# A change to a kernel

A Trainium2 kernel in raw Bass for eight cores. Each change is traced through the code before it is run; then its result is given, and at the end why.

## The inputs

From the reference program:

~~~python
kernel_name = 'mk_perceiver_d1_seqx_r2_5f099f'
~~~

The reference program's inputs, by name, type and shape, before any split over the cores:

~~~text
x: float32 [32, 64, 512]
ctx_512: float32 [32, 512, 256]
L0_xattn_Wq: float32 [512, 512]
L0_xattn_bq: float32 [512]
L0_xattn_Wk: float32 [256, 512]
L0_xattn_bk: float32 [512]
L0_xattn_Wv: float32 [256, 512]
L0_xattn_bv: float32 [512]
L0_attn_Wq: float32 [512, 512]
L0_attn_bq: float32 [512]
L0_attn_gq: float32 [512]
L0_attn_betaq: float32 [512]
L0_attn_Wk: float32 [512, 512]
L0_attn_bk: float32 [512]
L0_attn_gk: float32 [512]
L0_attn_betak: float32 [512]
L0_attn_Wv: float32 [512, 512]
L0_attn_bv: float32 [512]
L0_attn_gv: float32 [512]
L0_attn_betav: float32 [512]
L0_attn_Wfq: float32 [512, 512]
L0_attn_bfq: float32 [512]
L0_attn_Wfk: float32 [512, 512]
L0_attn_bfk: float32 [512]
L0_attn_ga: float32 [512]
L0_attn_ba: float32 [512]
L0_attn_W1: float32 [512, 2048]
L0_attn_b1: float32 [2048]
L0_attn_W2: float32 [2048, 512]
L0_attn_b2: float32 [512]
L0_ffn_gate_w: float32 [512, 8]
L0_ffn_experts: float32 [8, 512, 512]
~~~

## The kernel

This version passes the check below. Parts that the changes do not touch are left out, as marked.

~~~python
import concourse.bass as bass
from concourse import mybir
from contextlib import ExitStack
CORES = 8
B, NQ, D = 32, 64, 512
BC = B // CORES
NK, KD = 512, 256
H, DH = 16, 32
MLP = 2048
E, SLOTS = 8, 8
P = 128
TOK = BC * NQ
T = TOK // P
BPT = P // NQ
DC, CC, KC = D // P, KD // P, NK // P
# ... lines 16 to 21 left out
R = T * E
# ... lines 23 to 37 left out
DENSE = E - GATHERED
U_GATHERED = U_EXP + 2 * DENSE
UNITS = U_EXP + 2 * E
# ... lines 41 to 60 left out
COL_WIDTH = len(COLS) * DC + MLP // P + DC * E
# ... lines 62 to 83 left out
    return SPLIT[:SPLIT.index(u) + 1]
def stage_slot(n):
    return n % STAGES
def in_stage(u):
    return stage_slot(SPLIT.index(u))
def second_half(j):
    return stage_slot(len(SPLIT) + j)
def build(nc, d, out):
    fp32 = mybir.dt.float32
    f32r = mybir.dt.float32r
    bf16 = mybir.dt.bfloat16
    u32 = mybir.dt.uint32
    ALU = mybir.AluOpType
    ACT = mybir.ActivationFunctionType
    AX = mybir.AxisListType.X
    PARTS = ((0, 0), (0, 1), (1, 0))
    ctx = ExitStack()
    with ctx:
        def sb(name, shape, dt=fp32):
            return ctx.enter_context(nc.sbuf_tensor(name, shape, dt))
        def sem(name):
            return ctx.enter_context(nc.semaphore(name))
        cst = sb("cst", [P, CONST_WIDTH])
        c = {n: cst[:, a:b] for n, (a, b) in CONST_COLS.items()}
        rows = sb("rows", [P, len(ROWS), D])
        row = {n: rows[:, i, :] for i, n in enumerate(ROWS)}
        cols = sb("cols", [P, COL_WIDTH])
        col = {n: cols[:, i * DC:(i + 1) * DC] for i, n in enumerate(COLS)}
        b1c = cols[:, len(COLS) * DC:len(COLS) * DC + MLP // P]
        gw = cols[:, len(COLS) * DC + MLP // P:COL_WIDTH].rearrange("p (c e) -> p c e", c=DC)
        res = sb("res", [P, T, D])
        xn = sb("xn", [P, T, D])
        bias_raw = xn[:, :, :].rearrange("p t f -> p (t f)")
        bias = sb("bias", [P, 2 * D], f32r)
        quad_of = sb("quad_of", [P, QUADS, P], f32r)
        idle = sb("idle", [P, 512], bf16)
        probs = sb("probs", [P, T, NK])
        pT = sb("pT", [P, T, KC, P])
        stage = sb("stage", [P, STAGES, UNIT])
        ring = sb("ring", [P, RING, 2, UNIT], f32r)
        xT = sb("xT", [P, 2, DC, TOK], f32r)
        G_SLOTS = 4
        gT = sb("gT", [P, G_SLOTS, 2, 2, TOK], f32r)
        oT = sb("oT", [P, 2, CC, TOK], f32r)
        qT = sb("qT", [P, 2, DC, TOK], f32r)
# ... lines 129 to 135 stand in the diff
        ctxT = area[:, HALF:2 * HALF].rearrange("p (c b k) -> p c b k", c=CC, b=BC)
        W = T * D
        at = [0]
        def place(width):
            at[0] += width
            return area[:, at[0] - width:at[0]]
        qn = place(W).rearrange("p (t f) -> p t f", t=T)
        pqT = qn.rearrange("p t f -> p (t f)").rearrange("p (c q) -> p c q", c=DC)
        kv = place(BC * DC * KVW)
        kn = kv[:, 0:W].rearrange("p (t f) -> p t f", t=T)
        kv = kv.rearrange("p (b c w) -> p b c w", b=BC, c=DC)
        sv = place(T * DC * KVW).rearrange("p (t c w) -> p t c w", t=T, c=DC)
        g32 = place(W).rearrange("p (s f q) -> p s f q", s=2, f=2)
        DENSE_PRODUCTS = DENSE * T
        KEPT = DENSE_PRODUCTS - 4
        kept = area[:, 0:KEPT * D].rearrange("p (n f) -> p n f", n=KEPT)
        held = area[:, KEPT * D:KEPT * D + PARTED * UNIT].rearrange("p (j k f) -> p j k f", j=PARTED, k=2)
        tail_at = KEPT * D + PARTED * UNIT
        wonT = area[:, tail_at:tail_at + 2 * T * P].rearrange("p (g t r) -> p g t r", g=2, t=T)
        routedT = area[:, tail_at + 2 * T * P:tail_at + 2 * T * P + DC * T * ROUTED].rearrange("p (k r) -> p k r", k=DC)
        assert tail_at + 2 * T * P + DC * T * ROUTED <= at[0]
        pk = place(W).rearrange("p (t f) -> p t f", t=T)
        y = pk
        on = place(W).rearrange("p (t f) -> p t f", t=T)
        wcode = on[:, 0, 0:T * P].rearrange("p (t s) -> p t s", t=T)
        wgate = on[:, 1, 0:T * P].rearrange("p (t s) -> p t s", t=T)
        lm = place(TOK)
        picks = lm[:, 0:T * P]
        s0kv = place(BC * DC * HC).rearrange("p (b c h) -> p b c h", b=BC, c=DC)
        aT = sb("aT", [P, CC * TOK])
        o32 = aT[:, :].rearrange("p (t c) -> p t c", t=T)
        aT = aT[:, :].rearrange("p (c q) -> p c q", c=CC)
        minus_half = sb("minus_half", [P, 1])
        amax = sb("amax", [P, T, 1])
        abias = sb("abias", [P, T])
        lsum = sb("lsum", [P, T])
        rl = sb("rl", [P, T])
        pm = sb("pm", [P, T, DC, DH])
        phi0 = sb("phi0", [P, DC])
        zero_key = sb("zero_key", [P, DC, HC])
        lneg = sb("lneg", [P, T, 2])
        lsm = sb("lsm", [P, T, 4])
        s0in = sb("s0in", [P, T, BPT * DC])
        den = sb("den", [P, T, DC, HC])
        gates_pad = sb("gates_pad", [P, DH])
        gates = gates_pad[:, 0:R]
# ... lines 182 to 191 left out
        raw_T = xn.rearrange("p t (c q) -> p t c q", c=DC)
# ... lines 193 to 201 left out
        NORMS = ["x", "x1", "q", "k", "v", "o", "y"]
        bn_all = sb("bn_all", [P, len(NORMS), T, 9])
        bn = {n: bn_all[:, i] for i, n in enumerate(NORMS)}
        mv = {n: sb("mv_" + n, [P, T, 2]) for n in NORMS}
        rstd = {n: sb("rstd_" + n, [P, T]) for n in NORMS}
        banks = ctx.enter_context(nc.psum_tensor("banks", [P, 8, 512], fp32))
        col_inv = banks[:, 1, 2 * R:3 * R]
        row_sum = banks[:, 1, 3 * R:3 * R + T]
        XT_BANKS = {"x": (2, 3), "x1": (2, 3), "o": (6, 4), "y": (6, 7)}
        XT_NTH = {"x": 0, "x1": 1, "o": 2, "y": 3}
        GATE_BANK = 0
        RAW_BANK = 1
# ... lines 214 to 233 left out
        def bank(k):
            return banks[:, k, :]
        def two_banks(k):
            return banks[:, k:k + 2, 0:2 * KVW].rearrange("p a (k w) -> p a k w", k=2)
        def split(ap, n):
            return ap.rearrange("p (a b) -> p a b", a=n)
        def bc(ap, n, shape):
            return ap.unsqueeze(n).broadcast_to(shape)
        def chunks(ap):
            return split(ap, 2)
# ... lines 244 to 265 left out
        rstd_ready = {n: sem("rstd_ready_" + n) for n in NORMS}
# ... lines 267 to 271 left out
        gs_mm, raw_mm, raw_ready, mean_ready = (sem(n) for n in ("gs_mm", "raw_mm", "raw_ready", "mean_ready"))
        xn_added, res_ready = [sem(f"xn_added{t}") for t in range(T)], sem("res_ready")
        xT_mm, xT_hi, xT_lo = sem("xT_mm"), sem("xT_hi"), sem("xT_lo")
# ... lines 275 to 279 left out
        x1_ready, x2_ready = sem("x1_ready"), sem("x2_ready")
# ... lines 281 to 289 left out
        gl_mm, gates_ready = sem("gl_mm"), sem("gates_ready")
# ... lines 291 to 318 left out
        def whole(i, j):
            if i == 0:
                return rows[:, 2 * j:2 * j + 2, :] if j < WHOLE else held[:, j - WHOLE]
            return split(stage[:, second_half(j), :], 2)
# ... lines 323 to 327 left out
        def low(eng, u):
            wait_high(eng, u)
            return eng.tensor_tensor(half(u, 1), stage[:, in_stage(u), :], half(u, 0).bitcast(fp32), ALU.subtract)
        block = ctx.enter_context(nc.Block())
        @block.sync
        def _(sp):
# ... lines 334 to 344 left out
            sp.dma_start(res[:, 0, :], d["x"][0]).then_inc(in_x[0], 16)
            sp.dma_start(res[:, 1, :], d["x"][1]).then_inc(in_x[1], 16)
# ... lines 347 to 353 left out
            for t in range(T):
                part = slice(t * HALF // T, (t + 1) * HALF // T)
                sp.dma_start(area[:, part], d["ctx"][:, part]).then_inc(in_ctx[t], 16)
                if t == 0:
                    sp.dma_start(cst[:, P:LATE], d["consts"][:, P:LATE]).then_inc(in_const, 16)
                    sp.wait_ge(xT_mm, T)
# ... lines 360 to 379 left out
            for n, (t, a, b) in enumerate(SCATTERS):
                part = slice(a * WIDTH, b * WIDTH)
                sp.wait_ge(x3_ready, n + 1)
                sp.dma_start(out[t][:, part], res[:, t, part]).then_inc(out_done, 16)
            sp.wait_ge(out_done, 16 * len(SCATTERS))
        @block.gpsimd
        def _(pool):
            count = [0]
            def edge(ins):
                ins.then_inc(pool_chain, 1)
                count[0] += 1
                return count[0]
            def rsqrt(n, t):
                pool.wait_ge(mv_ready[n], t + 1)
                pool.tensor_tensor(rstd[n][:, t:t + 1], mv[n][:, t, 1:2], minus_half[:, :], ALU.pow)\
                    .then_inc(rstd_ready[n], 1)
# ... lines 396 to 401 left out
            def quads():
                pool.wait_ge(in_const, 16)
                for q in range(QUADS):
                    pool.tensor_scalar(quad_of[:, q, :], c["ones"], c["block_mask"][:, P + q:P + q + 1], None, ALU.mult)\
                        .then_inc(quads_ready, 1)
            def add_norm(t):
                pool.wait_ge(norm_ready["x1"], t + 1)
                pool.tensor_tensor(res[:, t, :], res[:, t, :], xn[:, t, :], ALU.add).then_inc(xn_added[t], 1)
            v = edge(pool.memset(minus_half[:, :], -0.5))
# ... lines 411 to 416 left out
            pool.tensor_tensor(bk_pair[:, :, 1], col["x_bk"], bk_pair[:, :, 0].bitcast(fp32), ALU.subtract).then_inc(vec_pairs, 1)
# ... lines 418 to 425 left out
            def residual(t):
                pool.wait_ge(norm_ready["o"], t + 1)
                pool.wait_ge(xn_added[t], 1)
                pool.tensor_tensor(res[:, t, :], res[:, t, :], on[:, t, :], ALU.add).then_inc(res_ready, 1)
# ... lines 430 to 454 left out
        def _(act):
            done = [0]
            def highs(upto):
                upto = split_upto(min(upto, U_GATHERED - 1))[1:]
                for u in upto[done[0]:]:
# ... lines 460 to 462 left out
                    act.copy(half(u, 0), stage[:, in_stage(u), :]).then_inc(hi_split, 1)
                done[0] = max(done[0], len(upto))
            def high_halves(dst, t, bk, mm, nth, ready):
                act.wait_ge(mm, nth)
                for i in range(2):
                    act.copy(dst[:, 0, 2 * i:2 * i + 2, tile_cols(t)], split(bank(bk), DC)[:, 2 * i:2 * i + 2, :])\
                        .then_inc(ready, 1)
            def norm_high(n, t):
                high_halves(xT, t, XT_BANKS[n][t], xT_mm, XT_NTH[n] * T + t + 1, xT_hi)
# ... lines 472 to 475 left out
            act.copy(bk_pair[:, :, 0], col["x_bk"]).then_inc(vec_high, 1)
# ... lines 477 to 485 left out
            act.copy(aT, banks[:, XK_BANKS, 0:TOK]).then_inc(aT_ready, 1)
# ... lines 487 to 490 left out
            def probs_copy(t):
                act.wait_ge(pT_mm, t + 1)
                act.copy(pT[:, t], split(bank(2 + t), KC)).then_inc(pT_ready, 1)
# ... lines 494 to 497 left out
            def attended_high(t):
                act.wait_ge(oT_mm, t + 1)
                act.copy(oT[:, 0, :, tile_cols(t)], split(bank(2 + t)[:, 0:CC * P], CC)).then_inc(oT_hi, 1)
# ... lines 501 to 539 left out
                    ins = act.activation(halves[:, o, :], halves[:, o, :], ACT.Tanh, bias=col["bfq"][:, f:f + 1])
                ins.then_inc(tanh_q, 1)
                act.wait_ge(tanh_q, u + 1)
                act.activation(pqT[:, 2 * u:2 * u + 2, :], halves, ACT.Identity, bias=1.0).then_inc(pq_ready, 1)
            def second_blocks(t):
                act.wait_ge(kv_mm, t + 1)
                for h in range(HC):
                    act.activation(kv[:, t * BPT + 1, :, h * DH:(h + 1) * DH].rearrange("p (a k) w -> p a k w", a=2),
                                   two_banks(KV_PAIRS[t][1])[:, :, :, h * DH:(h + 1) * DH], ACT.Copy,
                                   scale=c["block_mask"][:, P + h:P + h + 1]).then_inc(kv_block, 1)
            def attended_T(t):
                act.wait_ge(xn_added[t], 1)
                act.wait_ge(xT_mm, XT_NTH["o"] * T + t + 1)
                for i in range(2):
                    act.copy(raw_T[:, t, 2 * i:2 * i + 2], split(bank(XT_BANKS["o"][t]), DC)[:, 2 * i:2 * i + 2]).then_inc(a32_ready, 1)
            queries_high(0)
            highs(12)
            keys_high(0)
            highs(13)
            queries_high(1)
            highs(11)
            probe_exp(0)
            key_features(0)
            keys_high(1)
            highs(U_W1[3])
            query_features(0)
            second_blocks(0)
            probe_exp(1)
            highs(U_W1[3] + 1)
            query_features(1)
            highs(U_W1[3] + 2)
            key_features(1)
            attended_T(0)
            second_blocks(1)
            norm_high("o", 0)
            highs(U_W1[3] + 4)
            attended_T(1)
            norm_high("o", 1)
            highs(STAGES + U_FK + 1)
            for u in range(MLP_UNITS):
                act.wait_ge(unit_mm, finished(U_W1[u]))
                if u >= 2:
                    act.wait_ge(g_ready, u - 1)
                for o in range(2):
                    f = 2 * u + o
                    ins = act.activation(g32[:, u % 2, o, :], bank(H1_BANKS[u % 4])[:, o * TOK:(o + 1) * TOK], ACT.Gelu,
# ... lines 586 to 598 stand in the diff
                wait_expert(act, e, t)
                act.copy(kept[:, n, :], bank(EXPERT_BANKS[n % len(EXPERT_BANKS)])).then_inc(kept_ready, 1)
            for n in range(KEPT):
                keep(n)
            for h, b in enumerate(GATHER_BANKS):
                act.wait_ge(gather_mm, h + 1)
                act.copy(routedT[:, 2 * h:2 * h + 2, :], split(bank(b)[:, 0:2 * T * ROUTED], 2)).then_inc(routedT_ready, 1)
            act.wait_ge(won_mm, 1)
            act.copy(wonT.rearrange("p g t r -> p (g t) r"), split(bank(WON_BANK), 2 * T)).then_inc(wonT_ready, 1)
            for g, b in enumerate(ROUTED_BANKS):
                act.wait_ge(routed_mm, g + 1)
                act.copy(routed[g], bank(b)[:, 0:(D, WIDTH)[g]]).then_inc(routed_ready, 1)
        @block.vector
        def _(dve):
            count = [0]
            def edge(ins):
                ins.then_inc(dve_chain, 1)
                count[0] += 1
                return count[0]
            def after(v):
                dve.wait_ge(dve_chain, v)
            done = [0]
            def lows(upto):
                upto = split_upto(min(upto, U_GATHERED - 1))
                for u in upto[done[0]:]:
                    if u not in POOL_UNITS:
                        low(dve, u).then_inc(lo_dve, 1)
                done[0] = max(done[0], len(upto))
            def stats(n, t, ap):
                after(edge(dve.bn_stats(bn[n][:, t, 0:6], ap)))
                dve.bn_aggr(mv[n][:, t, :], bn[n][:, t, :]).then_inc(mv_ready[n], 1)
            def norm(n, t, out_, in_):
                dve.wait_ge(rstd_ready[n], t + 1)
                dve.tensor_scalar(out_, in_, mv[n][:, t, 0:1], rstd[n][:, t:t + 1], ALU.subtract, ALU.mult)\
                    .then_inc(norm_ready[n], 1)
            def like(vector, ap):
                return split(vector, DC) if len(ap.shape) == 3 else vector
            def centre(n, t, out_, in_, gain):
                dve.wait_ge(in_rows[n], 16)
                dve.wait_ge(mv_ready[n], t + 1)
                return edge(dve.scalar_tensor_tensor(out_, in_, mv[n][:, t, 0:1], like(row[gain], in_), ALU.subtract, ALU.mult))
            def scale(n, t, out_, in_, shift, centred):
                after(centred)
                dve.wait_ge(rstd_ready[n], t + 1)
                dve.scalar_tensor_tensor(out_, in_, rstd[n][:, t:t + 1], like(row[shift], in_), ALU.mult, ALU.add)\
                    .then_inc(norm_ready[n], 1)
            def low_halves(dst, t, bk, hi, nth, ready):
                dve.wait_ge(hi, 2 * nth + 2)
                for i in range(2):
                    dve.tensor_tensor(dst[:, 1, 2 * i:2 * i + 2, tile_cols(t)], split(bank(bk), DC)[:, 2 * i:2 * i + 2, :],
                                      dst[:, 0, 2 * i:2 * i + 2, tile_cols(t)].bitcast(fp32), ALU.subtract)\
                        .then_inc(ready, 1)
            def norm_low(n, t):
                low_halves(xT, t, XT_BANKS[n][t], xT_hi, XT_NTH[n] * T + t, xT_lo)
# ... lines 653 to 655 left out
            after(edge(dve.memset(bn_all[:, :, :, 8:9], D * LN_EPS)))
            for t in range(T):
                dve.wait_ge(in_x[t], 16)
                stats("x", t, res[:, t, :])
            for t in range(T):
                norm("x", t, xn[:, t, :], res[:, t, :])
# ... lines 662 to 666 left out
            for f in range(DC):
                dve.wait_ge(qT_hi, f + 1)
                dve.scalar_tensor_tensor(qT[:, 1, f, :], q_bank(f),
                                         col["x_bq"][:, f:f + 1], qT[:, 0, f, :].bitcast(fp32),
                                         ALU.add, ALU.subtract).then_inc(qT_lo, 1)
            for t in range(T):
# ... lines 673 to 676 left out
                max_done = edge(dve.tensor_reduce(amax[:, t, 0:1], bank(6 + t), AX, ALU.max))
# ... lines 678 to 680 left out
                after(max_done)
                dve.wait_ge(s0_ready, t + 1)
                dve.scalar_tensor_tensor(abias[:, t:t + 1], amax[:, t, 0:1], s0_of[t], s0_of[t],
                                         ALU.add, ALU.subtract, reverse1=True).then_inc(abias_ready, 1)
# ... lines 685 to 688 left out
            dve.tensor_scalar(row_base[:, :], c["block_mask"][:, P + 1:P + 2], float(NQ), None, ALU.mult)
            dve.wait_ge(tanh_0, 1)
            after(edge(dve.tensor_scalar(phi0[:, :], phi0[:, :], 1.0, None, ALU.add)))
            zk_done = edge(dve.tensor_tensor(zero_key[:, :, :], bc(phi0[:, :], 2, [P, DC, HC]),
                                             bc(c["block_mask"][:, P:KVW], 1, [P, DC, HC]), ALU.mult))
            def attended_low(t):
                dve.wait_ge(oT_hi, t + 1)
                dve.tensor_tensor(oT[:, 1, :, tile_cols(t)], split(bank(2 + t)[:, 0:CC * P], CC),
                                  oT[:, 0, :, tile_cols(t)].bitcast(fp32), ALU.subtract).then_inc(oT_lo, 1)
            for i in range(2):
                dve.wait_ge(bias_high, i + 1)
                part = slice(i * D, (i + 1) * D)
                dve.scalar_tensor_tensor(bias[:, part], bias_raw[:, part], c["bias_low"], bias[:, part].bitcast(fp32),
                                         ALU.mult, ALU.add).then_inc(bias_ready, 1)
# ... lines 703 to 709 left out
            dve.tensor_tensor(res[:, 0, :], bank(4), xn[:, 0, :], ALU.add).then_inc(xn_added[0], 1)
            norm_low("x1", 0)
            wait_tile(dve, "x_v", 1)
            dve.tensor_tensor(res[:, 1, :], bank(5), res[:, 1, :], ALU.add).then_inc(x1_ready, 1)
            dve.wait_ge(x1_ready, 1)
            stats("x1", 1, res[:, 1, :])
            norm("x1", 1, xn[:, 1, :], res[:, 1, :])
# ... lines 717 to 727 left out
            def values(t):
                b = split(bank(V_BANKS[t]), DC)
# ... lines 730 to 734 left out
            def probes(t):
                probe = probe_of[t]
                dve.wait_ge(QT_mm, t + 1)
                v = edge(dve.tensor_reduce(probe, bank(QT_BANKS[t]).rearrange("p (c b q) -> p c b q", c=DC, b=BPT),
                                           AX, ALU.add))
                dve.wait_ge(zeroed, 1)
                after(v)
                dve.tensor_tensor(pm[:, t, :, t * BPT * HC:(t + 1) * BPT * HC].rearrange("p c (b h) -> p c b h", b=BPT),
                                  bc(probe, 3, [P, DC, BPT, HC]),
                                  c["probe_mask"].unsqueeze(1).unsqueeze(1).broadcast_to([P, DC, BPT, HC]), ALU.mult)\
                    .then_inc(pm_ready, 1)
            def probe_max(t):
# ... lines 747 to 749 left out
                after(edge(dve.tensor_tensor(lw, lw, c["off_batch"][:, tile_cols(t)], ALU.add)))
                after(edge(dve.tensor_reduce(lneg[:, t, 0:1], lw, AX, ALU.max)))
                dve.tensor_scalar(lneg[:, t, 1:2], lneg[:, t, 0:1], 0.0, -1.0, ALU.max, ALU.mult).then_inc(lm_ready, 1)
            def probe_scores(t):
                lw, s0_exp = logits_of(t)
                dve.wait_ge(exp_ready, t + 1)
                after(edge(dve.tensor_tensor(lsm[:, t, 2:3], lsm[:, t, 0:1], s0_exp, ALU.add)))
                after(edge(dve.reciprocal(lsm[:, t, 3:4], lsm[:, t, 2:3])))
                dve.tensor_scalar(lm[:, tile_cols(t)], lw, lsm[:, t, 3:4], None, ALU.mult)
                mine = slice(t * BPT * DC, (t + 1) * BPT * DC)
                dve.scalar_tensor_tensor(s0in[:, t, :], s0_exp.broadcast_to([P, BPT * DC]), lsm[:, t, 3:4],
                                         c["row_is_bc"][:, mine], ALU.mult, ALU.mult).then_inc(score_ready, 1)
            def weighted_keys(t):
                score, by_batch = scores_of(t)
                dve.wait_ge(ex_mm, t + 1)
                after(zk_done)
                s0_done = edge(dve.tensor_tensor(
                    s0kv[:, t * BPT:(t + 1) * BPT], bc(by_batch.rearrange("p (b c) -> p b c", b=BPT), 3, [P, BPT, DC, HC]),
                    zero_key[:, :, :].unsqueeze(1).broadcast_to([P, BPT, DC, HC]), ALU.mult))
                for i in range(2):
# ... lines 770 to 772 left out
                    dve.scalar_tensor_tensor(by_head, by_head, 1.0, bc(score[:, heads], 2, [P, H // 2, DH]), ALU.add, ALU.mult)\
                        .then_inc(pk_ready, 1)
                return s0_done
            def blocks(t, s0_done):
                dve.wait_ge(kv_mm, t + 1)
                after(s0_done)
                for bt in range(BPT):
# ... lines 780 to 784 left out
                    after(edge(dve.tensor_tensor(sums, sums, s0kv[:, t * BPT + bt].rearrange("p (a k) h -> p a k h", a=2), ALU.add)))
                    dve.tensor_tensor(
                        kv[:, t * BPT + bt, :, first:KVW].rearrange("p (a k) w -> p a k w", a=2), found[:, :, :, first:KVW],
                        c["block_mask"][:, first:KVW].unsqueeze(1).unsqueeze(1).broadcast_to([P, 2, 2, KVW - first]), ALU.mult)\
# ... lines 789 to 791 left out
            def inverses(t):
                dve.wait_ge(nd_mm, t + 1)
                after(edge(dve.tensor_scalar(den[:, t, :, :].rearrange("p (a k) h -> p a k h", a=2),
                                             products(t)[:, :, :, P:KVW], DEN_EPS, None, ALU.add)))
                return edge(dve.reciprocal(den[:, t, :, :], den[:, t, :, :]))
            def attended(t):
                after(inverses(t))
                for a in range(2):
                    v = edge(dve.tensor_tensor(
                        bank(ON_BANKS[t])[:, a * 256:(a + 1) * 256].rearrange("p (k h e) -> p k h e", k=2, h=HC),
                        products(t)[:, a, :, 0:P].rearrange("p k (h e) -> p k h e", h=HC),
                        bc(den[:, t, 2 * a:2 * a + 2, :], 3, [P, 2, HC, DH]), ALU.mult))
                after(v)
# ... lines 805 to 812 left out
            project("k", 0)
            keys(0)
            project("q", 1)
            queries_low(0)
            probes(0)
            queries(1)
            keys_low(0)
            project("k", 1)
            lows(13)
            keys(1)
            probe_max(0)
            queries_low(1)
            project("v", 0)
            probe_scores(0)
            keys_low(1)
            values(0)
            s0_done = weighted_keys(0)
            probes(1)
            project("v", 1)
            values(1)
            probe_max(1)
            blocks(0, s0_done)
            probe_scores(1)
            attended(0)
            centred = attended_centre(0)
            s0_done = weighted_keys(1)
            attended_scale(0, centred)
            blocks(1, s0_done)
            norm_low("o", 0)
            attended(1)
            attended_scale(1, attended_centre(1))
            norm_low("o", 1)
            lows(STAGES + U_FK + 1)
            for u in range(MLP_UNITS):
                dve.wait_ge(g_raw, u + 1)
                if u >= G_SLOTS:
                    dve.wait_ge(unit_mm, U_W2[u - G_SLOTS] + 1)
                after(edge(dve.tensor_copy(gT[:, u % G_SLOTS, 0], g32[:, u % 2])))
                dve.tensor_tensor(gT[:, u % G_SLOTS, 1], g32[:, u % 2], gT[:, u % G_SLOTS, 0].bitcast(fp32), ALU.subtract)\
                    .then_inc(g_ready, 1)
                lows(splittable(U_W1[u] - (u < EARLY)))
            def x2(t):
                wait_tile(dve, "w2", t)
                dve.wait_ge(res_ready, t + 1)
                dve.tensor_tensor(res[:, t, :], bank(2 + t), res[:, t, :], ALU.add).then_inc(x2_ready, 1)
                dve.wait_ge(x2_ready, t + 1)
# ... lines 859 to 886 stand in the diff
                dve.wait_ge(cs_mm, r + 1)
                after(edge(dve.reciprocal(col_inv, bank(1)[:, 0:R])))
                after(edge(dve.tensor_tensor(gates[:, :], gates[:, :], col_inv, ALU.mult)))
                after(edge(dve.tensor_reduce(row_sum, split(gates[:, :], T), AX, ALU.add)))
                after(edge(dve.reciprocal(row_sum, row_sum)))
                dve.tensor_tensor(split(gates[:, :], T), split(gates[:, :], T), bc(row_sum, 2, [P, T, E]), ALU.mult)\
                    .then_inc(sink_done, 1)
                if r == 1:
                    norm_low("y", 1)
            dve.wait_ge(gates_mm, 1)
            by_expert_row = bank(GATE_BANK)[0:RB, 0:NQ]
            after(edge(dve.max(top_v[0:RB], by_expert_row)))
            after(edge(dve.max_index(top_i[0:RB], top_v[0:RB], by_expert_row)))
            after(edge(dve.tensor_scalar(top_f[0:RB], top_i[0:RB], row_base[0:RB], None, ALU.add)))
            dve.tensor_tensor(picks[0:RB].rearrange("p (r b s) -> p r b s", r=R, b=BPT),
                              top_f[0:RB].unsqueeze(1).unsqueeze(1).broadcast_to([RB, R, BPT, SLOTS]),
                              bc(by_row, 3, [RB, R, BPT, SLOTS]), ALU.mult).then_inc(picks_ready, 1)
            dve.wait_ge(picks_mm, 1)
            slots = split(bank(1)[:, 0:T * P], T)
            dve.tensor_scalar(chosen, slots[:, :, DENSE * BS:E * BS], c["token_id"], None, ALU.is_equal).then_inc(chosen_ready, 1)
            after(edge(dve.scalar_tensor_tensor(wcode, slots, c["token_id"], bc(c["slot_code"], 1, [P, T, P]),
                                                ALU.is_equal, ALU.mult)))
            after(edge(dve.tensor_reduce(best[:, 0, :], wcode, AX, ALU.max)))
            after(edge(dve.tensor_scalar(best[:, 1, :], best[:, 0, :], 0.5, None, ALU.max)))
            after(edge(dve.tensor_tensor(wcode, wcode, bc(best[:, 1, :], 2, [P, T, P]), ALU.is_equal)))
            dve.wait_ge(won_zeroed, 1)
            by_slot = split(gates[:, :], T)
            for t in range(T):
                dve.tensor_tensor(won[:, 0, t, :].rearrange("p (e t s) -> p e t s", e=WHOLE, t=T)[:, :, t, :],
                                  split(wcode[:, t, DENSE * BS:(DENSE + WHOLE) * BS], WHOLE),
                                  bc(by_slot[:, t, DENSE:DENSE + WHOLE], 2, [P, WHOLE, BS]), ALU.mult).then_inc(won_ready, 1)
                dve.tensor_tensor(won[:, 1, t, :].rearrange("p (n e t s) -> p n e t s", n=PIECES, e=PARTED, t=T)[:, :, :, t, :],
                                  bc(split(wcode[:, t, (DENSE + WHOLE) * BS:E * BS], PARTED), 1, [P, PIECES, PARTED, BS]),
                                  by_slot[:, t, DENSE + WHOLE:E].unsqueeze(1).unsqueeze(3).broadcast_to([P, PIECES, PARTED, BS]),
                                  ALU.mult).then_inc(won_ready, 1)
            by_expert = [w.rearrange("p t (e s) -> p (t e) s", e=E) for w in (wgate, wcode)]
            after(edge(dve.tensor_tensor(by_expert[0], by_expert[1], bc(gates[:, :], 2, [P, R, BS]), ALU.mult)))
            after(edge(dve.tensor_reduce(gate_of[:, :], by_expert[0], AX, ALU.add)))
            last = {}
            for i, n in enumerate(ADD_ORDER):
                e, t = EXPERT_ORDER[n]
                if n < KEPT:
                    dve.wait_ge(kept_ready, n + 1)
                    product = kept[:, n, :]
                else:
                    wait_expert(dve, e, t)
# ... lines 933 to 935 left out
                dve.scalar_tensor_tensor(res[:, t, :], product, gate_of[:, t * E + e:t * E + e + 1], res[:, t, :],
                                         ALU.mult, ALU.add).then_inc(added, 1)
                last[t] = i + 1
            for n, (t, a, b) in enumerate(SCATTERS):
                part = split(res[:, t, a * WIDTH:b * WIDTH], b - a)
# ... lines 941 to 944 left out
        def _(pe):
# ... lines 946 to 949 left out
            def transposes(bk, in_, n):
                for k in range(n):
                    ins = pe.transpose(bank(bk)[:, k * P:(k + 1) * P], in_(k), ident)
                return ins
# ... lines 954 to 999 left out
                    if i == 0:
                        between()
                if t == 0:
                    ins.then_inc(tile0_mm, 1)
            def norm_transposes(n, t, bk, src, mm):
                pe.wait_ge(norm_ready[n], t + 1)
                transposes(bk, lambda k: src[:, t, k * P:(k + 1) * P], DC).then_inc(mm, 1)
            def x_transposes(n, t, src):
                norm_transposes(n, t, XT_BANKS[n][t], src, xT_mm)
            def half_ready(n, t, i, l=1):
                pe.wait_ge(xT_lo if l == 1 else xT_hi, 2 * (XT_NTH[n] * T + t) + i + 1)
            def both_ready(n):
                def ready(l, k):
                    if k % 2 == 0:
                        half_ready(n, T - 1, k // 2, l)
                return ready
            pe.wait_ge(idle_ready, 1)
            def load_up(n, bk=7):
                for _ in range(n):
                    pe.matmul(bank(bk), res[:, 0, 0:P], res[:, 0, :], start=True, stop=True)
            keep_clock(8)
            pe.wait_ge(in_x[0], 16)
            load_up(1)
            pe.wait_ge(in_ident, 16)
            pe.matmul(bank(4), ident, res[:, 0, :], start=True, stop=False)
            for t in range(T):
                x_transposes("x", t, xn)
            load_up(1)
            for u in range(2):
                stationary(U_XQ + u, [q_bank(2 * u + o) for o in range(2)], xT, both_ready("x") if u == 0 else lambda l, k: None,
                           BY_PART if u == 0 else BY_OUTPUT)
            def by_key_bias(t):
                for k in range(DC):
                    for l in range(2):
                        ins = pe.matmul(bank(S0_BANKS[t])[:, 0:2], qT[:, l, k, tile_cols(t)], bk_pair[:, k, :],
                                        start=(k == 0 and l == 0), stop=(k == DC - 1 and l == 1))
                ins.then_inc(s0_mm, 1)
            stationary(U_XK, [banks[:, XK_BANKS][:, o, 0:TOK] for o in range(2)], qT, lambda l, k: pe.wait_ge((qT_hi, qT_lo)[l], k + 1), BY_INPUT)
            pe.wait_ge(vec_pairs, 1)
            by_key_bias(0)
            pe.wait_ge(in_ctxT, 16)
            pe.wait_ge(aT_ready, 1)
            for t in range(T):
                for k in range(CC):
                    for bt in range(BPT):
                        b = t * BPT + bt
# ... lines 1046 to 1052 stand in the diff
            def probs_context(t, chunks=range(KC)):
                pe.wait_ge(in_ctx[t], 16)
                pe.wait_ge(pT_ready, t + 1)
                for k in chunks:
                    for bt in range(BPT):
                        ins = pe.matmul(bank(t)[bt * NQ:(bt + 1) * NQ, 0:KD], pT[:, t, k, bt * NQ:(bt + 1) * NQ],
                                        ctxs[:, t * BPT + bt, k, :], start=(k == 0), stop=(k == KC - 1))
                if k == KC - 1:
                    ins.then_inc(pv_mm, 1)
            def attended_transposes(t):
                pe.wait_ge(o_ready, t + 1)
                transposes(2 + t, lambda k: o32[:, t, k * P:(k + 1) * P], CC).then_inc(oT_mm, 1)
            def attended_values(t):
                moving(U_XV, bank(4 + t), lambda l, k: oT[:, l, k, tile_cols(t)],
# ... lines 1067 to 1072 stand in the diff
            attended_transposes(0)
            add_bias(bank(5), "x_bv")
            probs_context(1, range(KC // 2))
            attended_values(0)
            probs_context(1, range(KC // 2, KC))
            add_bias(bank(Q_BANKS[0]), "bq")
            attended_transposes(1)
            add_bias(bank(K_BANKS[0]), "bk")
            add_bias(bank(V_BANKS[0]), "bv")
            x_transposes("x1", 0, xn)
            attended_values(1)
            pe.wait_ge(xn_added[0], 1)
            add_bias(bank(Q_BANKS[1]), "bq")
            def query_transposes(t):
                norm_transposes("q", t, QT_BANKS[t], qn, QT_mm)
            def key_transposes(t):
                norm_transposes("k", t, KT_BANKS[t], kn, KT_mm)
            def probe_logits(t):
                pe.wait_ge(pm_ready, t + 1)
                pe.wait_ge(KT_lo, 2 * (t + 1))
                lw, _ = logits_of(t)
                for l in range(2):
                    for k in range(DC):
                        ins = pe.matmul(lw[k * DH:(k + 1) * DH, :], pm[:, t, k, :], kT[:, l, k, tile_cols(t)].bitcast(fp32),
                                        start=(l == 0), stop=(l == 1))
                ins.then_inc(lg_mm, 1)
            def token_scores(t):
                pe.wait_ge(score_ready, t + 1)
                score, by_batch = scores_of(t)
                pe.matmul(score, lm[:, tile_cols(t)], c["head_of_row"], start=True, stop=True)
                pe.matmul(by_batch, c["row_to_feature"], s0in[:, t, :], start=True, stop=True).then_inc(ex_mm, 1)
            def key_features(t, within=lambda k: None):
                if t == 1:
                    pe.wait_ge(pq_ready, 1)
                projection(U_FK, t, FK_BANKS, kT, "bfk", ready=lambda l, i: pe.wait_ge((KT_hi, KT_lo)[l], 2 * t + i + 1),
                           within=within)
            def query_features(u):
                if u == 1:
                    pe.wait_ge(KT_lo, 2 * T)
                stationary(U_FQ + u, chunks_of(FQ_BANKS[u]), qT, lambda l, k: pe.wait_ge((QT_hi, QT_lo)[l], 2 + k // 2 + 1))
            def keys_by_values(t):
                pe.wait_ge(ones_set, 1)
                pe.wait_ge(norm_ready["v"], t + 1)
                if t == 1:
                    pe.wait_ge(pq_ready, 2)
                for k in range(DC):
# ... lines 1119 to 1136 left out
            def early_up(u, t):
                wait_unit(pe, U_W1[u])
                for o in range(2):
                    for k in range(DC):
# ... lines 1141 to 1143 left out
                        ins = pe.matmul(bank(H1_BANKS[u])[:, o * TOK + t * P:o * TOK + (t + 1) * P],
                                        native(U_W1[u])[:, at:at + P], raw_T[:, t, k, :],
# ... lines 1146 to 1150 left out
            projection(U_K, 0, K_BANKS, xT, between=lambda: x_transposes("x1", 1, xn))
            projection(U_Q, 1, Q_BANKS, xT, ready=lambda l, i: half_ready("x1", 1, i, l))
            query_transposes(0)
            projection(U_K, 1, K_BANKS, xT, "bk")
            key_transposes(0)
            projection(U_V, 0, V_BANKS, xT)
            query_transposes(1)
            probe_logits(0)
            key_features(0)
            key_transposes(1)
            projection(U_V, 1, V_BANKS, xT)
            token_scores(0)
            query_features(0)
            keys_by_values(0)
            probe_logits(1)
            query_features(1)
            by_queries(0, 0)
            token_scores(1)
            key_features(1, within=lambda k: by_queries(0, 1) if k == 1 else None)
            keep_clock(4, 6)
            keys_by_values(1)
            x_transposes("o", 0, on)
            early_up(0, 0)
            for u in range(2):
                by_queries(1, u)
            for u in range(1, EARLY):
                early_up(u, 0)
            pe.wait_ge(mv_ready["o"], T)
            add_bias(bank(2), "b2")
            x_transposes("o", 1, on)
            add_bias(bank(3), "b2")
            for u in range(EARLY):
                early_up(u, 1)
            def down(u, t, between=lambda k: None):
                last = u == MLP_UNITS - 1
                ins = moving(U_W2[u], bank(2 + t), lambda l, k: gT[:, u % G_SLOTS, l, k, tile_cols(t)], last=last, between=between)
                if t == T - 1:
                    ins.then_inc(unit_mm, 1)
                elif last:
                    ins.then_inc(tile0_mm, 1)
            for what, u in MLP_ORDER[EARLY:-SKEW]:
                if what == "w1":
                    if u >= 4:
                        pe.wait_ge(g_raw, u - 3)
                    stationary(U_W1[u], chunks_of(H1_BANKS[u % 4]), xT,
                               lambda l, k: half_ready("o", T - 1, k // 2, l) if k % 2 == 0 else None)
                else:
# ... lines 1198 to 1206 stand in the diff
                    ins = pe.matmul(bank(GATE_BANK)[:, t * E:(t + 1) * E], raw_T[:, t, k, :], gw[:, k, :],
                                    start=(k == 0), stop=(k == DC - 1))
                ins.then_inc(gl_mm, 1)
            for u in range(MLP_UNITS - SKEW, MLP_UNITS):
                pe.wait_ge(g_ready, u + 1)
                down(u, 0)
# ... lines 1213 to 1230 stand in the diff
                    x_transposes("y", 1, y)
                if rest == 0 and 0 <= r < SINKHORN_ROUNDS:
                    if r == 0:
                        pe.wait_ge(gates_ready, 1)
                    else:
                        pe.wait_ge(sink_done, r)
                    pe.matmul(bank(1)[:, 0:R], c["same_batch"], gates[:, :], start=True, stop=True).then_inc(cs_mm, 1)
                if n == LAST_ROUND + 6:
                    pe.wait_ge(sink_done, SINKHORN_ROUNDS)
                    for b in range(BPT):
                        ins = pe.matmul(bank(GATE_BANK)[b * DH:(b + 1) * DH, 0:NQ], gates_pad[:, :], ident[:, b * NQ:(b + 1) * NQ],
                                        start=True, stop=True)
                    ins.then_inc(gates_mm, 1)
                if n == LAST_ROUND + 14:
                    pe.wait_ge(picks_ready, 1)
                    pe.matmul(bank(1)[:, 0:T * P], c["ones"][0:RB, :], picks[0:RB, :], start=True, stop=True).then_inc(picks_mm, 1)
            def dense(n, i):
                e, t = EXPERT_ORDER[n]
                if i == 0 and n >= len(EXPERT_BANKS):
                    pe.wait_ge(kept_ready, n - len(EXPERT_BANKS) + 1)
                ins = moving(U_EXP + 2 * e + i, bank(EXPERT_BANKS[n % len(EXPERT_BANKS)]),
                             lambda l, k: xT[:, l, 2 * i + k, tile_cols(t)],
                             first=(i == 0), last=(i == 1), between=lambda k: routing(12 * n + 6 * i + k),
                             ready=lambda l: half_ready("y", t, i, l))
                if t == T - 1:
                    ins.then_inc(unit_mm, 1)
                elif i == 1:
                    ins.then_inc(tile0_mm, 1)
            for n in range(DENSE_PRODUCTS):
                for i in range(2):
                    dense(n, i)
            pe.wait_ge(chosen_ready, 1)
            for h, b in enumerate(GATHER_BANKS):
                by_slots = bank(b)[:, 0:2 * T * ROUTED].rearrange("p (k e t s) -> p k e t s", k=2, e=GATHERED, t=T)
                for t in range(T):
                    for k in range(2):
                        at = (2 * h + k) * P
                        ins = pe.matmul(by_slots[:, k, :, t, :], y[:, t, at:at + P], split(chosen[:, t, :], GATHERED),
                                        start=True, stop=True)
                ins.then_inc(gather_mm, 1)
            S = T * BS
            def slots_of(j, k):
                return routedT[:, k, j * S:(j + 1) * S]
            for i in range(2):
                pe.wait_ge(routedT_ready, i + 1)
# ... lines 1276 to 1309 left out
def constants():
# ... lines 1311 to 1328 left out
    put("slot_code", (p % SLOTS * E + p // BS + 1)[None, :])
# ... lines 1330 to 1333 left out
def kernel(**inputs):
# ... lines 1335 to 1348 left out
    experts = [moving(a["L0_ffn_experts"][e]) for e in range(E)]
    units += [half for e in range(DENSE) for half in experts[e]]
    units += [experts[e][i] for i in range(2) for e in range(DENSE, E)]
# ... lines 1352 to 1356 left out
    gate = a["L0_ffn_gate_w"].reshape(DC, P, E).transpose(1, 0, 2).reshape(P, DC * E)
# ... lines 1358 to 1365 left out
    for core in range(CORES):
# ... lines 1367 to 1379 left out
~~~

## The check

Each version is built for the chip and then run in the instruction-level simulator with its race detector on. The run must end, and the outputs must be finite and agree with the reference within bounds. A version can fail by a data race, a semaphore race, a deadlock, NaN or inf, wrong values, a read of memory that it has not written, or a refusal by the build. The simulator fills memory that was never written with NaN and refuses most reads of bytes that still belong to an earlier tile.

## Change 1, to the kernel above

~~~diff
--- before.py
+++ after.py
@@ -129,7 +129,7 @@
         kT = sb("kT", [P, 2, DC, TOK], f32r)
         bk_pair = sb("bk_pair", [P, DC, 2], f32r)
         gate_sum = sb("gate_sum", [P, E])
-        mean_part = sb("mean_part", [P, T, E])
+        mean_part = sb("mean_part", [P, E])
         area = sb("area", [P, 2 * BC * NK * CC])
         HALF = BC * NK * CC
         ctxs = area[:, 0:HALF].rearrange("p (b k c) -> p b k c", b=BC, k=KC)
@@ -586,13 +586,12 @@
                                          bias=b1c[:, f:f + 1])
                 ins.then_inc(g_raw, 1)
                 highs(splittable(U_W1[u] - (u < EARLY)))
-            def raw_copy(t):
-                act.wait_ge(raw_mm, t + 1)
-                act.copy(raw_T[:, t], split(bank(RAW_BANK), DC)).then_inc(raw_ready, 1)
-            raw_copy(0)
             highs(U_GATHERED - 1)
+            act.wait_ge(xT_mm, XT_NTH["y"] * T + 1)
+            act.copy(raw_T[:, 0], split(bank(XT_BANKS["y"][0]), DC)).then_inc(raw_ready, 1)
             norm_high("y", 0)
-            raw_copy(1)
+            act.wait_ge(raw_mm, 1)
+            act.copy(raw_T[:, 1], split(bank(RAW_BANK), DC)).then_inc(raw_ready, 1)
             norm_high("y", 1)
             def keep(n):
                 e, t = EXPERT_ORDER[n]
@@ -859,28 +858,26 @@
                 stats("y", t, res[:, t, :])
             def y_norm(t):
                 norm("y", t, y[:, t, :], res[:, t, :])
-            def gate_mean(t):
-                dve.wait_ge(rstd_ready["y"], t + 1)
-                dve.tensor_scalar(mean_part[:, t, :], gate_sum[:, :], mv["y"][:, t, 0:1], rstd["y"][:, t:t + 1], ALU.mult, ALU.mult)\
+            def gate_values():
+                dve.wait_ge(rstd_ready["y"], T)
+                dve.tensor_scalar(mean_part[:, :], gate_sum[:, :], mv["y"][:, 1, 0:1], rstd["y"][:, 1:2], ALU.mult, ALU.mult)\
                     .then_inc(mean_ready, 1)
-            def gate_values(t):
-                dve.wait_ge(mean_ready, t + 1)
-                dve.wait_ge(gl_mm, t + 1)
-                return edge(dve.scalar_tensor_tensor(gates[:, t * E:(t + 1) * E], bank(GATE_BANK)[:, t * E:(t + 1) * E],
-                                                     rstd["y"][:, t:t + 1], mean_part[:, t, :], ALU.mult, ALU.subtract))
+                dve.wait_ge(mean_ready, 1)
+                dve.wait_ge(gl_mm, T)
+                return edge(dve.scalar_tensor_tensor(gates[:, E:T * E], bank(GATE_BANK)[:, E:T * E],
+                                                     rstd["y"][:, 1:2], mean_part[:, :], ALU.mult, ALU.subtract))
             dve.wait_ge(gs_mm, 1)
             after(edge(dve.tensor_reduce(gate_sum[:, :], bank(GATE_BANK)[:, T * E:(T + DC) * E].rearrange("p (c e) -> p e c", c=DC),
                                          AX, ALU.add)))
             x2(0)
             y_norm(0)
-            gate_mean(0)
             lows(U_GATHERED - 2)
-            gate_values(0)
             lows(U_GATHERED - 1)
             norm_low("y", 0)
+            dve.wait_ge(gl_mm, 1)
+            dve.tensor_copy(gates[:, 0:E], bank(GATE_BANK)[:, 0:E])
             x2(1)
-            gate_mean(1)
-            after(gate_values(1))
+            after(gate_values())
             dve.tensor_scalar(gates[:, :], gates[:, :], GATE_MIN, None, ALU.max).then_inc(gates_ready, 1)
             y_norm(1)
             for r in range(SINKHORN_ROUNDS):
@@ -1046,7 +1043,6 @@
                         ins = pe.matmul(bank(6 + t)[bt * NQ:(bt + 1) * NQ, :], aT[:, k, b * NQ:(b + 1) * NQ], ctxT[:, k, b, :],
                                         start=(k == 0), stop=(k == CC - 1))
                 ins.then_inc(sc_mm, 1)
-            by_key_bias(1)
             def probs_transposes(t):
                 pe.wait_ge(probs_ready, t + 1)
                 transposes(2 + t, lambda k: probs[:, t, k * P:(k + 1) * P], KC).then_inc(pT_mm, 1)
@@ -1067,6 +1063,7 @@
                        ready=lambda l: pe.wait_ge((oT_hi, oT_lo)[l], t + 1))\
                     .then_inc(unit_mm if t == T - 1 else tile0_mm, 1)
             probs_transposes(0)
+            by_key_bias(1)
             probs_context(0)
             probs_transposes(1)
             add_bias(bank(4), "x_bv", first=False)
@@ -1198,9 +1195,9 @@
                     pe.wait_ge(g_ready, u + 1)
                     for t in range(T):
                         down(u, t)
-            def raw_transposes(t):
-                pe.wait_ge(x2_ready, t + 1)
-                transposes(RAW_BANK, lambda k: res[:, t, k * P:(k + 1) * P], DC).then_inc(raw_mm, 1)
+            def raw_transposes():
+                pe.wait_ge(x2_ready, T)
+                transposes(RAW_BANK, lambda k: res[:, 1, k * P:(k + 1) * P], DC).then_inc(raw_mm, 1)
             def gate_logits(t):
                 pe.wait_ge(raw_ready, t + 1)
                 for k in range(DC):
@@ -1213,18 +1210,17 @@
             pe.matmul(bank(GATE_BANK)[:, T * E:(T + DC) * E], c["ones"], gw.rearrange("p c e -> p (c e)"), start=True, stop=True)\
                 .then_inc(gs_mm, 1)
             for n, u in enumerate(range(MLP_UNITS - SKEW, MLP_UNITS)):
-                if n == 1:
-                    raw_transposes(0)
                 if n == 2:
+                    x_transposes("y", 0, y)
+                if n == 3:
                     gate_logits(0)
-                    x_transposes("y", 0, y)
                 down(u, 1)
             FIRST_ROUND, PER_ROUND = 11, 6
             LAST_ROUND = FIRST_ROUND + PER_ROUND * (SINKHORN_ROUNDS - 1)
             def routing(n):
                 r, rest = divmod(n - FIRST_ROUND, PER_ROUND)
                 if n == 5:
-                    raw_transposes(1)
+                    raw_transposes()
                 if n == 8:
                     gate_logits(1)
                 if n == FIRST_ROUND + 3:
~~~

### Trace

1. Hunks in order.
 - `mean_part` shrinks from [P, T, E] to [P, E].
 - ACT: the tile 0 raw copy moves behind `highs(U_GATHERED - 1)` and reads bank 6, waiting on `xT_mm`. Tile 1 waits `raw_mm` 1.
 - DVE: `gate_mean`/`gate_values` cover tile 1 only. Tile 0 becomes a `tensor_copy` of bank 0, columns 0:8, after `gl_mm` 1.
 - PE: `by_key_bias(1)` moves behind `probs_transposes(0)`.
 - PE: `raw_transposes` covers tile 1 only (bank 1, `x2_ready` T).
 - PE tail: `x_transposes("y", 0, y)` is at n == 2 and `gate_logits(0)` at n == 3. `routing(5)` calls the new form.

2. Arithmetic of tile 0. The old value was rstd·(x·gw) − gate_sum·mean·rstd. `norm("y", ...)` writes (x − mean)·rstd without gain or shift, so y·gw is the same quantity. `transposes` fills bank 6 with chunk k at k*P, and `split(bank, DC)` gives [P, 4, 128], the shape of `raw_T[:, 0]`. The raw copy is fp32, so no f32r rounding enters. The values agree up to fp32 order.

3. Semaphore counts. T = 2, XT_NTH["y"] = 3, so ACT waits `xT_mm` ≥ 7. The x, x1 and o transposes give 6 and y tile 0 gives the seventh. `raw_ready` goes to 1 and then 2, and `gate_logits(t)` waits t + 1. `raw_mm` now totals 1, matching the wait. `mean_ready` totals 1 and its wait is 1. `gl_mm` is 1 then 2, with waits 1 and T. Every count is met exactly.

4. Is `n == 3` reached? The loop covers MLP_UNITS − SKEW to MLP_UNITS − 1. SKEW is left out. If it were 3, `gate_logits(0)` would never issue. MLP_UNITS is 8 (two 128-row outputs per unit), and G_SLOTS = 4 allows four live gT units, so SKEW = 4 fits. The shown lines do not contradict it, so n = 0..3 are units 4..7.

5. Does ACT's new order close a cycle? PE at n = 3 waits `raw_ready` 1 before `down(7, 1)`. ACT gives it only after `highs(U_GATHERED - 1)`, whose ring wait (lines 460 to 462) is left out. If the last split needed U_W2[7] finished, PE and ACT would wait on each other.
 - The `won` rearrangements give 16·2·WHOLE = 128, so WHOLE = 4. PARTED = 1 and DENSE = 3 fit, which gives six dense units with U_EXP + 5 last.
 - If every unit took a ring slot in order, a ring of 6 would make that unit displace U_EXP − 1 = U_W2[7]: a cycle. On the same assumption a ring of 7 would displace U_W2[6], finished by `down(6, 1)` at n == 2, ahead of the wait.

6. Which ring size do printed lines favour? The earlier calls are a check, assuming the usual unit order: XQ 0-1, XK 2, XV 3, Q 4-5, K 6-7, V 8-9, features 10-13, W1 from 14. `highs(12)` comes after `queries_high(0)`, when Q (unit 5) is finished; counted by unit number alone, 12 − 7 = 5. `highs(U_W1[3])` follows `keys_high(1)`, when K (unit 7) is finished and V is not. With three early units outside SPLIT its index is 14, and 14 − 7 = 7. The next call follows V's second tile, and 15 − 7 = 8. Each fits a ring of 7 with no stall, while 6 would stall the second. This is inference, not proof, but it leans away from the cycle.

7. Other waits in the same stretch. PE's y transposes need `norm_ready["y"]` 1, which DVE gives in `y_norm(0)` before any `lows`. `x2(0)` needs tile 0 of W2, complete after the `down(u, 0)` loop. DVE's `lows` depend on ACT's highs, which depend on `down(6, 1)` at most. The DVE wait on `gl_mm` 1 needs PE n = 3, which needs only ACT's copy. `norm_low("y", 0)` needs `norm_high`, later on ACT, and not PE. `x2(1)` comes after the gl wait and needs `down(7, 1)`, which follows `gate_logits(0)`. No cycle apart from step 5.

8. Bank 6. PE writes it, then ACT reads it twice, then DVE's `norm_low` reads it after `xT_hi` from the later ACT instruction. The PSUM page of the Trainium skill calls ScalarE and VectorE queues strict FIFO, so the raw copy is over first. Does a later dense product overwrite bank 6? It waits `half_ready("y", 0, ...)` on `xT_lo`, later than both readers.

9. Bank 0. DVE reads columns 0:8 while PE might write `gate_logits(1)`. PE needs `raw_ready` 2, from `raw_mm` 1, from `x2_ready` 2, which DVE increments in `x2(1)` behind the copy. Ordered. The has_written bits do not matter to columns already complete, since first_mm clears bits, not data.

10. `gates[:, 0:E]` has no increment. The full `tensor_scalar` over `gates` follows `after(gate_values())`. That edge comes from a later DVE instruction than the copy, and `x2(1)` and its stats put waited increments in between too. FIFO completion covers the read. `gates` tile 1 is written by `gate_values` itself, and `mean_part` is read after `mean_ready`.

11. raw_T aliases xn. Tile 0's last readers are `early_up(u, 0)` and `residual` inputs. `xT_mm` 7 comes from a PE instruction after all of `early_up`, so the write is ordered. Pool's `add_norm` use of xn precedes `attended_T`, by `xn_added`. Bank 1: `raw_transposes` now first writes it in the dense phase, after all Gelu reads, and its `cs_mm` matmul comes behind `gate_logits(1)`, which waits for ACT's copy.

12. `by_key_bias(1)` behind `probs_transposes(0)`. PE now waits `probs_ready` 1 first. Does tile 0's softmax need `s0_mm` 2? The DVE loop writes `abias` for tile 0 with `s0_ready` ≥ 1 and increments `abias_ready` before tile 1's wait, so per-tile ordering shows on DVE. The lines that make `s0_ready` and the exp are left out, so a wait for both there cannot be excluded. Operands are qT and `bk_pair`, complete since `vec_pairs` and the XK waits. If S0_BANKS[1] were bank 3, the transposes of tile 1 come later behind `probs_ready` 2, which needs tile 1's bias. A clash with bank 2's reader is not shown.

13. Weighing. No certain fault is found. The riskiest new dependence is `gate_logits(0)` before `down(7, 1)` on an ACT copy queued behind every dense split. By step 5's assumption it would deadlock with a ring of 6, and the placement of `highs(U_W1[3])` favours 7 over that. The riskiest new access, `gates[:, 0:E]` from bank 0, is closed by `dve.wait_ge(gl_mm, 1)` and by `x2_ready` holding PE back. The forecast is a pass, with deadlock as the main alternative.

Verdict before the run: it passes the check (chance of passing: 73 in 100).

### Result

The version passed the check. It also gave the right result on a Trainium2 chip.

## Why change 1 passed

A near version failed with a data race:

~~~text
PsumBankConflict: PSUM bank conflict (core 0): PE WRITE(banks) and the earlier DVE READ(banks) both use PSUM bank 0, partitions 0-31, and nothing orders them: the earlier instruction is DVE instruction #173 and engine PE is only synchronized with DVE instructions through #169.
Prior Instruction I-855 : DVE TensorCopy wait:S[gl_mm]>=1 out=[dt.float32@gates_pad_set:[[32, 128], [1, 8]]] in=[dt.float32@banks_set:[[4096, 128], [1, 8]]] 
[cut]
~~~

From that version to this one:

~~~diff
--- before.py
+++ after.py
@@ -863,6 +863,4 @@
                 dve.tensor_scalar(mean_part[:, :], gate_sum[:, :], mv["y"][:, 1, 0:1], rstd["y"][:, 1:2], ALU.mult, ALU.mult)\
                     .then_inc(mean_ready, 1)
-                dve.wait_ge(gl_mm, 1)
-                dve.tensor_copy(gates[:, 0:E], bank(GATE_BANK)[:, 0:E])
                 dve.wait_ge(mean_ready, 1)
                 dve.wait_ge(gl_mm, T)
@@ -877,4 +875,6 @@
             lows(U_GATHERED - 1)
             norm_low("y", 0)
+            dve.wait_ge(gl_mm, 1)
+            dve.tensor_copy(gates[:, 0:E], bank(GATE_BANK)[:, 0:E])
             x2(1)
             after(gate_values())
@@ -1213,4 +1213,6 @@
                 if n == 2:
                     x_transposes("y", 0, y)
+                if n == 3:
+                    gate_logits(0)
                 down(u, 1)
             FIRST_ROUND, PER_ROUND = 11, 6
@@ -1218,6 +1220,4 @@
             def routing(n):
                 r, rest = divmod(n - FIRST_ROUND, PER_ROUND)
-                if n == 3:
-                    gate_logits(0)
                 if n == 5:
                     raw_transposes()
~~~

The tightest place is PSUM bank 0. Tile 0's logits lie in `bank(GATE_BANK)[:, 0:E]`, and `gate_logits(1)` writes tile 1's columns of the same bank. Disjoint columns do not help: the PSUM page forbids two engines in one bank and quadrant at once.

In this version, `dve.tensor_copy(gates[:, 0:E], bank(GATE_BANK)[:, 0:E])` stands before `x2(1)`. The second `x2_ready` increment comes from the add in `x2(1)`, behind the copy on DVE. PE's `pe.wait_ge(x2_ready, T)` then gates the raw transposes. They give `raw_mm` 1, ACT's copy gives `raw_ready` 2, and only then does `gate_logits(1)` write.

In the near version the copy stood inside the `gate_values` function, after `x2(1)`. The same chain orders PE only up to the `x2(1)` add. The message matches: the copy is DVE #173 and PE is synchronized through #169. The printed order add, `bn_stats`, `bn_aggr`, `mean_part`, copy makes #169 that add. The message does not name the PE instruction; it is likely a matmul of `gate_logits(1)`.

The new source is also sound: bank 6 holds transposed normalized y. The mean and rstd correction is therefore rightly dropped for tile 0. The chip run gave the right result too.

The trace in hindsight. Step 9 decided it: it names the chain that here starts behind the copy, and in the near version starts ahead of it.

Step 7 is false in "and not PE": `norm_high("y", 0)` waits for `xT_mm` 7, which PE gives; this was harmless, as those transposes stand at n == 2 on PE and themselves wait only for `y_norm(0)`, which is earlier on DVE.

Step 8's "ACT reads it twice" holds for the bank's contents, but takes three instructions: one raw copy and two `high_halves` copies of half the bank each. Its closing of dense writes rests on the unprinted `moving` and `EXPERT_BANKS`.

Step 11 is false in "`residual` inputs": `residual` reads `res` and `on`, not xn.

Steps 4 to 6 guessed SKEW, the unit order and the ring size. The pass settles that `gl_mm` 1 arrives and that no cycle forms, but not that the ring is 7. Step 12's doubt about `s0_mm` is settled too.

To carry over. When a read of a shared PSUM bank moves within its engine's queue, check that the chain of semaphore increments which releases the bank's next writer on PE starts at that read or at a compute instruction or a drain behind it on the reading engine, even if the columns are disjoint.
